# A change to a kernel

A Trainium2 kernel in raw Bass. Each change is traced through the code before it is run; then its result is given, and at the end why.

## The inputs

From the reference program:

~~~python
kernel_name = 'mk_seq_postln_d1_jaxref_r8_0e9e3f'
~~~

The reference program's inputs, by name, type and shape:

~~~text
L0_attn_x: float32 [4, 1024, 256]
L0_attn_Wq: float32 [256, 2048]
L0_attn_Wk: float32 [256, 512]
L0_attn_Wv: float32 [256, 512]
L0_attn_Wo: float32 [2048, 256]
L0_ffn_gate_w: float32 [8, 256]
L0_ffn_w_up: float32 [704, 256]
L0_ffn_w_gate: float32 [704, 256]
L0_ffn_w_down: float32 [256, 704]
L0_ffn_up_A: float32 [8, 16, 256]
L0_ffn_up_B: float32 [8, 704, 16]
L0_ffn_gate_A: float32 [8, 16, 256]
L0_ffn_gate_B: float32 [8, 704, 16]
L0_ffn_down_A: float32 [8, 16, 704]
L0_ffn_down_B: float32 [8, 256, 16]
~~~

## The kernel

This version passes the check below. Parts that the changes do not touch are left out, as marked.

~~~python
from contextlib import ExitStack
from types import SimpleNamespace
import concourse.bass as bass
from concourse import mybir
F32 = mybir.dt.float32
F32R = mybir.dt.float32r
BF16 = mybir.dt.bfloat16
ALU = mybir.AluOpType
ACT = mybir.ActivationFunctionType
AX = mybir.AxisListType
P = 128
D = 256
DC = D // P
B, T = 4, 1024
HEADS, KV, HD, WIN = 16, 4, 128, 64
GT2 = 512
TT2 = GT2 // P
REP = HEADS // KV
GT = 256
GW = GT // WIN
NG = B * T // GT
GPB = T // GT
TT = GT // P
NT = B * T // P
E, R, HID = 8, 16, 704
HC = -(-HID // P)
# ... lines 27 to 30 left out
ER = E * R
FFN_SHAPES = [(DC, HID), (DC, HID), (DC, ER), (DC, ER), (1, HID), (1, HID), (HC, ER), (1, D), (HC, D)]
# ... lines 33 to 36 left out
BIG = 3e38
EPS = 1e-5
HI, LO = 0, 1
# ... lines 40 to 50 left out
def product(eng, out, stationary, moving, chunks, start=True, stop=True):
    last = None
    n = len(chunks) * len(PARTS)
    for k, c in enumerate(chunks):
        for j, (a, b) in enumerate(PARTS):
            m = k * len(PARTS) + j
# ... lines 57 to 62 stand in the diff
    raw_up, raw_gt, raw_up_a, raw_gt_a, raw_up_b, raw_gt_b, raw_down_a, raw_down_b, raw_down = w.raw
    at = [0]
# ... lines 65 to 74 left out
    w.gate = parts(DC, WHOLE)
    w.down = parts(HC, D)
    w.up_a, w.gate_a = parts(DC, ER), parts(DC, ER)
# ... lines 78 to 95 stand in the diff
    top, mask_tok = keep.top, keep.mask_tok
# ... lines 97 to 104 stand in the diff
        n_q, n_k = 2 * DC * HEADS * HD, 2 * DC * KV * HD
        wq_sb, wk_sb, wv_sb = (split_area[:, a:b].rearrange("p (a c n) -> p a c n", a=2, c=DC)
# ... lines 107 to 115 left out
        neg_s = local("neg_s", [P, 2 * GW, P])
        neg_max = local("neg_max", [P, 2 * GW])
        row_sum = local("row_sum", [P, 2 * GW])
# ... lines 119 to 125 stand in the diff
        mean_var = local("mean_var", [P, TT, 2])
        var_eps = local("var_eps", [P, TT])
        minus_half = keep.minus_half
        rstd = local("rstd", [P, TT])
        x1_cur = local("x1_cur", [P, TT, D])
        x1t = local("x1t", [P, DC, GT])
        mask = local("mask", [P, P])
        mask_first = local("mask_first", [P, P])
        mask_table = local("mask_table", [P, NG, WIN])
        logits = local("logits", [P, NT * E])
        same = local("same", [P, NT, E])
# ... lines 137 to 150 stand in the diff
        w_hi, w_lo = sem("w_hi"), sem("w_lo")
        ident_ready, masks_ready, filled = sem("ident_ready"), sem("masks_ready"), sem("filled")
# ... lines 153 to 155 left out
        q_done, q_copied = sem("q_done"), sem("q_copied")
# ... lines 157 to 159 left out
        s_done, max_done, exp_done = sem("s_done"), sem("max_done"), sem("exp_done")
        inv_done, prob_ready = sem("inv_done"), sem("prob_ready")
        pt_done, pt_hi, pt_lo = sem("pt_done"), sem("pt_hi"), sem("pt_lo")
        o_done, o_hi, o_lo = sem("o_done"), sem("o_hi"), sem("o_lo")
        wo_done, y_read = sem("wo_done"), sem("y_read")
        stats_done, mean_done, var_ready, rstd_ready, x1_ready = (
            sem("stats_done"), sem("mean_done"), sem("var_ready"), sem("rstd_ready"), sem("x1_ready"))
        x1t_done, x1t_copied, logit_done, logit_copied = (
# ... lines 168 to 174 stand in the diff
        with nc.Block() as block:
            @block.sync
            def _(sp_):
                def load_x(i):
                    need(sp_, xt_done, i)
                    sp_.dma_start(x_in[:, :, :], x_tiles[i]).then_inc(x_loaded, 16)
                def load_res(i):
                    need(sp_, y_read, i)
                    sp_.dma_start(x_res[:, :, :], x_tiles[i]).then_inc(res_loaded, 16)
                def store_x1(i):
                    sp_.wait_ge(x1_ready, i + 1)
                    sp_.dma_start(x1_tiles[i], x1_cur[:, :, :]).then_inc(x1_stored, 16)
                load_x(0)
                sp_.dma_start(raw_wk, wk.rearrange("(c p) n -> p c n", p=P)).then_inc(wk_loaded, 16)
# ... lines 189 to 194 left out
                sp_.dma_start(gate_sb[:, :, :], gate_wt.rearrange("(c p) n -> p c n", p=P)).then_inc(gate_loaded, 16)
                load_x(1)
                for g in range(KV):
                    sp_.wait_ge(w_lo, AT_WQ[g])
                    sp_.dma_start(raw_wo[g], wo_rows[:, g * REP:(g + 1) * REP, :]).then_inc(wo_loaded[g], 16)
                load_x(2)
                load_res(0)
                sp_.wait_ge(w_lo, AT_WO[-1])
                for out, src in ffn_loads:
                    sp_.dma_start(out, src).then_inc(ffn_loaded, 16)
# ... lines 205 to 208 left out
                for i in (NG - 2, NG - 1):
                    load_res(i)
                    store_x1(i - 1)
# ... lines 212 to 219 stand in the diff
                def then_wait(instruction, count):
                    instruction.then_inc(filled, 1)
                    pool.wait_ge(filled, count)
                then_wait(pool.memset(ident[:, :], 0.0), 1)
# ... lines 224 to 246 left out
                first = mask_table[:, :, :].rearrange("p (b g) k -> p b g k", b=B)[:, :, 0, :]
# ... lines 248 to 251 left out
                pool.memset(v_sb[WIN:P, 0, :, :].bitcast(F32), 0.0).then_inc(carry_zero, 1)
                pool.wait_ge(carry_zero, 2)
                pool.memset(minus_half[:, :], -0.5).then_inc(half_ready, 1)
                pool.wait_ge(half_ready, 1)
                for e in range(E):
                    pool.memset(order[:, e:e + 1], float(E - e)).then_inc(order_ready, 1)
                    pool.wait_ge(order_ready, e + 1)
                pool.memset(keep.ones[:, :], 1.0).then_inc(consts_ready, 1)
                pool.wait_ge(consts_ready, 1)
                pool.tensor_copy(keep.ident_bf[:, :], ident[:, :]).then_inc(consts_ready, 1)
# ... lines 262 to 265 left out
                def rstd_of(i):
                    pool.wait_ge(var_ready, i + 1)
# ... lines 268 to 275 stand in the diff
                    pe.wait_ge(x_loaded, 16 * (i + 1))
# ... lines 277 to 323 left out
                def scores(i, g):
                    s = 4 * i + g
                    for b in range(2):
# ... lines 327 to 332 left out
                        for t in range(4):
                            w, pair = 2 * b + t // 2, t % 2
# ... lines 335 to 385 left out
                def group(i, first, last):
                    for g in range(KV):
                        transpose_prob(i, g)
                        if not (last and g == 3):
                            scores(i + (g + 1) // KV, (g + 1) % KV)
                        if not (last and g >= 2):
                            project_q(i + (g + 2) // KV, (g + 2) % KV)
                        head_out(i, g)
                        if g == 1 and not last:
                            transpose_x(i + 1)
                        if g == 2:
                            if not last:
                                project_k(i + 1)
                                pe.wait_ge(xt_lo, i + 2)
                            if not first:
                                transpose_x1(i - 1)
                        if g == 3:
                            if not last:
                                project_v(i + 1)
                            if not first:
                                gate_logits(i - 1)
                        if not (first and g == 0):
                            project_out(i - (g == 0), (g - 1) % KV)
# ... lines 409 to 415 left out
                group(0, True, False)
                pe.wait_ge(gate_loaded, 16)
# ... lines 418 to 424 stand in the diff
            @block.scalar
# ... lines 426 to 431 stand in the diff
                        act.wait_ge(pt_done, 2 * s + b + 1)
                        need(act, o_done, 2 * s + b - 1)
                        act.activation(pt_sb[:, HI, 2 * b:2 * b + 2, :].rearrange("p w n -> p (w n)"),
                                       po[b][:, :], ACT.Copy).then_inc(pt_hi, 1)
                def exps(i, g, b):
                    s = 4 * i + g
                    act.wait_ge(max_done, 2 * s + b + 1)
                    need(act, pt_done, 2 * s + b - 1)
                    for t in range(4):
                        n, w = 4 * b + t, 2 * b + t // 2
                        out, src = prob[:, n, :], neg_s[:, n, :]
                        if w % 2 == 0:
                            out = out.rearrange("p (a k) -> p a k", a=2)[:, ::-1, :]
                            src = src.rearrange("p (a k) -> p a k", a=2)
# ... lines 446 to 482 left out
                def group(i, first, last):
                    for g in range(KV):
# ... lines 485 to 502 left out
                        if last:
                            if g == 0:
                                act.wait_ge(ffn_loaded, 16 * len(ffn_loads))
                                act.wait_ge(k_done, 2 * NG)
# ... lines 507 to 514 stand in the diff
                def split_q(g):
# ... lines 516 to 518 left out
                act.wait_ge(wk_loaded, 16)
# ... lines 520 to 522 left out
                act.wait_ge(wv_loaded, 16)
# ... lines 524 to 534 left out
                group(0, True, False)
# ... lines 536 to 541 stand in the diff
                def lo_part(out, src, hi):
                    return dve.tensor_tensor(out, src, hi.bitcast(F32), ALU.subtract)
                def stand(n):
                    dve.memset(spare[:, n:n + 1], 0.0)
                def prob_lo(i, g):
                    s = 4 * i + g
                    for b in range(2):
                        dve.wait_ge(pt_hi, 2 * s + b + 1)
                        lo_part(pt_sb[:, LO, 2 * b:2 * b + 2, :].rearrange("p w n -> p (w n)"), po[b][:, :],
                                pt_sb[:, HI, 2 * b:2 * b + 2, :].rearrange("p w n -> p (w n)")).then_inc(pt_lo, 1)
# ... lines 552 to 566 left out
                def normalise(i, g):
                    s = 4 * i + g
                    for b in range(2):
# ... lines 570 to 572 left out
                        tiles = prob[:, 4 * b:4 * b + 4, :]
# ... lines 574 to 632 left out
                def group(i, first, last):
                    for g in range(KV):
# ... lines 635 to 654 left out
                        if g == 3:
                            if not last:
# ... lines 657 to 669 stand in the diff
                step, splits_seen = [0], [0]
                def routed(instruction):
# ... lines 672 to 678 stand in the diff
                        return per_tile.unsqueeze(2).to_broadcast([P, count, E])
# ... lines 680 to 697 stand in the diff
                def split_q(g):
                    cols = slice(g * REP * HD, (g + 1) * REP * HD)
# ... lines 700 to 708 left out
                v_lo_of(0)
# ... lines 710 to 732 stand in the diff
        [product_z, c_rows, gated, mixed_sb] = carve(raw, [(4, GT2), (4, GT2), (2, GT2), (1, GT2)])
# ... lines 734 to 740 stand in the diff
        mask_delta = local("mask_delta", [P, GT2])
        parts = local("parts", [P, 2, 3, 2, GT2], F32R)
# ... lines 743 to 750 left out
        mask_wide = local("mask_wide", [P, 2, TT2, ER], BF16)
# ... lines 752 to 754 left out
        diag = local("diag", [2 * B, 2 * B])
# ... lines 756 to 775 stand in the diff
        part_hi, part_lo, down_done = sem("part_hi"), sem("part_lo"), sem("down_done")
# ... lines 777 to 812 left out
        with nc.Block() as block:
            @block.sync
            def _(sp_):
                def load_x1(n):
                    need(sp_, x1t_done, n)
                    sp_.dma_start(x1_in[:, :, :], x1_tiles[n]).then_inc(x1_loaded, 16)
                def load_res(n):
                    need(sp_, out_read, n)
                    sp_.dma_start(x1_res[:, :, :], x1_tiles[n]).then_inc(res_loaded, 16)
# ... lines 822 to 827 stand in the diff
                    load_x1(n + 1)
# ... lines 829 to 833 left out
                sp_.wait_ge(out_stored, 16 * NG2)
            @block.gpsimd
            def _(pool):
                def widen_masks(n):
                    need(pool, mask_done, n)
                    for k in range(2):
                        src = mask_tok[:, k, :, :].rearrange("p t e -> p (t e)")[:, bass.ds(n * (TT2 * E), TT2 * E)]
                        pool.tensor_copy(mask_wide[:, k, :, :].rearrange("p t (e r) -> p (t e) r", r=R),
                                         src.unsqueeze(2).to_broadcast([P, TT2 * E, R])).then_inc(mask_wide_ready, 1)
# ... lines 843 to 850 left out
                def rstd_of(n):
                    pool.wait_ge(var_ready, n + 1)
                    need(pool, norm_done, n)
                    pool.tensor_tensor(rstd[:, :], var_eps[:, :], minus_half[:, :], ALU.pow).then_inc(rstd_ready, 1)
# ... lines 855 to 859 left out
                def z_delta_lo(n, p):
                    pool.wait_ge(z_hi, 4 * n + 2)
                    pool.tensor_tensor(z_delta[:, p, 0, LO, :], product_z[:, 1, :], z_delta[:, p, 0, HI, :].bitcast(F32),
                                       ALU.subtract).then_inc(z_up_delta_lo, 1)
                def sum_y(n):
                    pool.wait_ge(y_read, 2 * n + 2)
                    pool.tensor_tensor(y_masked[:, 0, :], y_masked[:, 0, :], y_masked[:, 1, :], ALU.add).then_inc(y_summed, 1)
                def group(n, p):
                    first = isinstance(n, int) and n == 0
                    last = isinstance(n, int) and n == NG2 - 1
                    if not first:
                        sum_y(n - 1)
                    if not last:
                        second_mask(n + 1, 1 - p)
                    if not first:
                        rstd_of(n - 1)
                    if not (isinstance(n, int) and n >= NG2 - 2):
                        widen_masks(n + 2)
# ... lines 878 to 884 stand in the diff
                widen_masks(1)
# ... lines 886 to 888 left out
                rstd_of(NG2 - 1)
            @block.tensor
# ... lines 891 to 907 stand in the diff
                        for t in range(TT2):
                            last = pe.transpose(banks[k][:, t * P:(t + 1) * P], c_wide[:, k, t, :], ident[:, :])
                    last.then_inc(c_done, 1)
                def low_rank_in(n, p, k):
# ... lines 912 to 918 stand in the diff
                    slot = {1: c_copied, 2: mask_copied, 3: x1t_lo}.get(j)
                    if slot:
                        pe.wait_ge(slot, 2 * n + 2 if n_is_last(n) else 2 * n + 4)
# ... lines 922 to 935 stand in the diff
                                       lambda a, c: z_first[:, p, k, a, :], (0,), start=False)
# ... lines 937 to 958 left out
                def down(n, j):
                    u = HC * n + j
                    if j == 0:
# ... lines 962 to 967 stand in the diff
                                            lambda a, rows: parts[rows, j % 2, 2, a, t * P:(t + 1) * P],
                                            lambda a, rows: down_sb[rows, a, j, :], j, weights_first=False,
# ... lines 970 to 978 left out
                def group(n, p):
                    first = isinstance(n, int) and n == 0
                    last = n_is_last(n)
# ... lines 982 to 987 stand in the diff
                            if j == 0:
                                turn_weights(n + 1, pair[1])
                            elif j == 1:
                                turn_masks(n + 1)
                            elif j == 2:
                                turn_x1(n + 1)
                            elif j >= HC - 2:
                                low_rank_in(n + 1, 1 - p, j - (HC - 2))
                        if j > 0 or not first:
                            before = (n, j - 1) if j > 0 else (n - 1, HC - 1)
                            down_low_rank(*before)
                            if j == 1:
                                if not first:
                                    fold(n - 1)
                                delta(n, p, j)
# ... lines 1003 to 1020 stand in the diff
                fold(NG2 - 1)
            @block.scalar
            def _(act):
# ... lines 1024 to 1037 stand in the diff
                        act.activation(c_rows[:, 2 * p + k, :], banks[k][:, :], ACT.Copy).then_inc(c_copied, 1)
                def z_hi_of(n, p, which, k):
                    act.wait_ge(z_masked, 4 * n + 2 * k + which + 1)
                    act.activation((z_first, z_delta)[which][:, p, k, HI, :], product_z[:, 2 * k + which, :], ACT.Copy).then_inc(z_hi, 1)
# ... lines 1042 to 1051 left out
                def part_hi_of(n, j, k):
# ... lines 1053 to 1059 left out
                    act.activation(parts[rows, j % 2, k, HI, :], gated[rows, k, :] if k < 2 else mixed_sb[rows, 0, :],
                                   ACT.Copy).then_inc(part_hi, 1)
                def y_hi_of(n):
                    act.wait_ge(y_summed, n + 1)
                    need(act, fold_done, n)
                    act.activation(y_parts[:, HI, :], y_masked[:, 0, :], ACT.Copy).then_inc(y_hi, 1)
                def group(n, p):
                    first = isinstance(n, int) and n == 0
# ... lines 1068 to 1073 stand in the diff
                            elif j == 1:
                                copy_masks(n + 1, 1 - p)
                            elif j == 2:
                                turned_hi(n + 1, 1 - p)
                        part_hi_of(n, j, 0)
                        if j >= HC - 2 and not last:
                            z_hi_of(n + 1, 1 - p, 0, j - (HC - 2))
                        silu(n, j, 1)
                        part_hi_of(n, j, 1)
                        part_hi_of(n, j, 2)
                        if j == HC - 2 and not last:
                            z_hi_of(n + 1, 1 - p, 1, 0)
                        if j == 0 and not first:
# ... lines 1087 to 1100 stand in the diff
            def _(dve):
                def lo_part(out_, src, hi):
                    return dve.tensor_tensor(out_, src, hi.bitcast(F32), ALU.subtract)
# ... lines 1104 to 1110 stand in the diff
                        need(dve, z_gate_delta_lo, n)
                        need(dve, z_up_delta_lo, n)
                    for which in range(2):
                        m = mask_rows[:, p, 0, :] if which == 0 else mask_delta[:, :]
                        dve.tensor_tensor(product_z[:, 2 * k + which, :], z_bank[k][:, :], m, ALU.mult).then_inc(z_masked, 1)
                def z_lo_of(n, p, which, k):
                    dve.wait_ge(z_hi, 4 * n + 2 * k + which + 1)
                    both = (z_first, z_delta)[which][:, p, k, :, :]
                    done = z_gate_delta_lo if which == 1 else z_lo
                    lo_part(both[:, LO, :], product_z[:, 2 * k + which, :], both[:, HI, :]).then_inc(done, 1)
                def gate(n, j, k):
# ... lines 1122 to 1124 left out
                    dve.tensor_tensor(gated[rows, k, :], gated[rows, k, :], sums(j)[1], ALU.mult).then_inc(gate_done, 1)
# ... lines 1126 to 1180 left out
                def group(n, p):
                    first = isinstance(n, int) and n == 0
# ... lines 1183 to 1211 left out
                def softmax_step(instruction):
                    step[0] += 1
                    instruction.then_inc(soft, 1)
                    dve.wait_ge(soft, step[0])
                by_seq = top[:, :, :].rearrange("p k (b t) -> p (k b) t", t=TPB)
                softmax_step(dve.tensor_reduce(tile_max[:, :], by_seq, AX.X, ALU.max))
# ... lines 1218 to 1239 stand in the diff
                add_out(NG2 - 1)
                norm_stats(NG2 - 1)
                norm_apply(NG2 - 1)
def build(nc, x, wq, wk, wv, wo, gate_wt, w_up, w_gate, w_down, up_a, up_b, gate_a, gate_b, down_a, down_b, out):
    x1_dram = nc.dram_tensor("x1_dram", [B * T, D], F32, kind="Internal").ap()
    with ExitStack() as ctx:
        def sem(name):
            return ctx.enter_context(nc.semaphore(name))
        def sbuf(name, shape, dt=F32):
            return ctx.enter_context(nc.sbuf_tensor(name, shape, dt))
        keep = SimpleNamespace(
            ident=sbuf("ident", [P, P]), ident_bf=sbuf("ident_bf", [P, P], BF16), ones=sbuf("ones", [P, P]),
# ... lines 1252 to 1258 stand in the diff
        def by_rows(w):
# ... lines 1260 to 1268 left out
        attention_phase(nc, sem, raw, split_area, experts, x, wq, wk, wv, wo, gate_wt, ffn_loads, x1_dram, keep)
        expert_phase(nc, sem, raw, experts, x1_dram, out, keep)
# ... lines 1271 to 1294 left out
~~~

## The check

Each version is built for the chip and then run in the instruction-level simulator with its race detector on. The run must end, and the outputs must be finite and agree with the reference within bounds. A version can fail by a data race, a semaphore race, a deadlock, NaN or inf, wrong values, a read of memory that it has not written, or a refusal by the build. The simulator fills memory that was never written with NaN and refuses most reads of bytes that still belong to an earlier tile.

## Change 1, to the kernel above

~~~diff
--- before.py
+++ after.py
@@ -57,6 +57,19 @@
             last = eng.matmul(out, stationary(a, c), moving(b, c), start=start and m == 0,
                               stop=stop and m == n - 1, skip_group_check=True)
     return last
+def turn_tiles(pe, banks, tokens, ident):
+    last = None
+    for c in range(DC):
+        for t in range(TT2):
+            last = pe.transpose(banks[c][:, t * P:(t + 1) * P], tokens[:, t, c * P:(c + 1) * P], ident[:, :])
+    return last
+def turn_mask_tiles(pe, banks, mask_wide, ident_bf):
+    last = None
+    for k in range(2):
+        for t in range(TT2):
+            last = pe.matmul(banks[k][:, t * P:(t + 1) * P], mask_wide[:, k, t, :], ident_bf[:, :],
+                             start=True, stop=True)
+    return last
 def expert_weights(raw, split_area, up_b, gate_b):
     w = SimpleNamespace()
     w.raw = carve(raw, FFN_SHAPES)
@@ -78,18 +91,21 @@
     w.down_a = parts(HC, ER)
     w.down_b = parts(D)
     w.up_b, w.gate_b = up_b, gate_b
+    start = sum(a * b for a, b in FFN_SHAPES[0:2])
+    w.first_mask_wide = raw[:, start:start + 2 * DC * ER].bitcast(BF16).rearrange("p (k t n) -> p k t n", k=2, t=TT2)
     whole, last_gate, last_up = slice(0, WHOLE), slice(WHOLE, WHOLE + HLAST), slice(WHOLE + HLAST, HPAD)
     tail = slice(WHOLE, HID)
     w.pads = [up_b[:, :, last_gate], gate_b[:, :, last_up]]
     w.splits = [
         [(lambda a: w.up_a[:, a, :, :], raw_up_a), (lambda a: w.gate_a[:, a, :, :], raw_gt_a),
-         (lambda a: w.up_b[:, a, whole], raw_up_b[:, 0, whole])],
-        [(lambda a: w.up_b[:, a, last_up], raw_up_b[:, 0, tail]), (lambda a: w.gate_b[:, a, 0:HID], raw_gt_b[:, 0, :]),
-         (lambda a: w.down_a[:, a, :, :], raw_down_a), (lambda a: w.down_b[:, a, :], raw_down_b[:, 0, :])],
+         (lambda a: w.up_b[:, a, whole], raw_up_b[:, 0, whole]), (lambda a: w.up_b[:, a, last_up], raw_up_b[:, 0, tail])],
+        [(lambda a: w.gate_b[:, a, 0:HID], raw_gt_b[:, 0, :]), (lambda a: w.down_a[:, a, :, :], raw_down_a),
+         (lambda a: w.down_b[:, a, :], raw_down_b[:, 0, :])],
         [(lambda a: w.up[:, a, :, whole], raw_up[:, :, whole]), (lambda a: w.up[:, a, :, last_up], raw_up[:, :, tail]),
          (lambda a: w.up[:, a, :, last_gate], raw_gt[:, :, tail])],
-        [(lambda a: w.gate[:, a, :, :], raw_gt[:, :, whole]), (lambda a: w.down[:, a, :, :], raw_down)],
+        [(lambda a: w.gate[:, a, :, :], raw_gt[:, :, whole])],
     ]
+    w.raw_down = raw_down
     return w
 def attention_phase(nc, sem, raw, split_area, experts, x, wq, wk, wv, wo, gate_wt, ffn_loads, x1_dram, keep):
     ident, ffn_loaded = keep.ident, keep.ffn_loaded
@@ -97,8 +113,6 @@
     with ExitStack() as ctx:
         def local(name, shape, dt=F32):
             return ctx.enter_context(nc.sbuf_tensor("attn_" + name, shape, dt))
-        def bank(name):
-            return ctx.enter_context(nc.psum_tensor("attn_" + name, [P, 512], F32))
         raw_wq = [carve(raw[:, g * RQ:], [(DC, REP * HD)])[0] for g in range(KV)]
         raw_wo = [carve(raw[:, g * RQ:], [(REP, D)])[0] for g in range(KV)]
         raw_wk, raw_wv = carve(raw[:, KV * RQ:], [(DC, KV * HD), (DC, KV * HD)])
@@ -119,7 +133,8 @@
         spare = local("spare", [P, 2 * KV + 1])
         row_inv = local("row_inv", [P, 2 * GW])
         prob = local("prob", [P, 2 * GW, P])
-        pt_sb = local("pt_sb", [P, 2, GW, REP * WIN], F32R)
+        pt_sb = keep.turned[:, :, :].rearrange("p a (w n) -> p a w n", w=GW)
+        x1t_first = keep.turned[:, :, :].rearrange("p a (c n) -> p a c n", c=DC)
         o_sb = local("o_sb", [P, 2, 2, TT, REP, P], F32R)
         summed = local("summed", [P, TT, D])
         stats = local("stats", [P, TT, 6])
@@ -137,14 +152,14 @@
         order = local("order", [P, E])
         chosen = local("chosen", [P, 2, NT, E])
         key = local("key", [P, NT])
-        qp = [bank("qp0"), bank("qp1")]
-        sp = [bank("sp0"), bank("sp1")]
-        po = [bank("po0"), bank("po1")]
-        yp = bank("yp")
-        mp = bank("mp")
+        qp = keep.banks[0:2]
+        sp = keep.banks[2:4]
+        po = keep.banks[4:6]
+        yp = keep.banks[6]
+        mp = keep.banks[7]
         x_loaded, res_loaded = sem("x_loaded"), sem("res_loaded")
-        wk_loaded, wv_loaded, gate_loaded, x1_stored = (
-            sem("wk_loaded"), sem("wv_loaded"), sem("gate_loaded"), sem("x1_stored"))
+        wk_loaded, wv_loaded, gate_loaded = sem("wk_loaded"), sem("wv_loaded"), sem("gate_loaded")
+        x1_stored = keep.x1_stored
         wq_loaded = [sem(f"wq_loaded{g}") for g in range(KV)]
         wo_loaded = [sem(f"wo_loaded{g}") for g in range(KV)]
         AT_WK, AT_WQ, AT_WV, AT_WO = 1, (2, 4, 5, 6), 3, (7, 8, 9, 10)
@@ -168,7 +183,8 @@
             sem("x1t_done"), sem("x1t_copied"), sem("logit_done"), sem("logit_copied"))
         mask_set = sem("mask_set")
         order_ready, consts_ready = sem("order_ready"), sem("consts_ready")
-        route = sem("route")
+        route, ROUTED_EARLY = sem("route"), 13
+        EARLY = (NG - 3) * TT
         e_hi, e_lo = sem("e_hi"), sem("e_lo")
         x_tiles = x.rearrange("(n t p) d -> n p t d", t=TT, p=P)
         x1_tiles = x1_dram.rearrange("(n t p) d -> n p t d", t=TT, p=P)
@@ -212,8 +228,6 @@
                 sp_.dma_start(keep.x1_in[:, :, :], x1_dram.rearrange("(n t p) d -> n p t d", t=TT2, p=P)[0])\
                     .then_inc(keep.x1_loaded, 16)
                 store_x1(NG - 1)
-                sp_.wait_ge(x1_stored, 16 * NG)
-                sp_.wait_ge(keep.x1_loaded, 16)
                 sp_.wait_ge(ffn_loaded, 16 * len(ffn_loads))
             @block.gpsimd
             def _(pool):
@@ -268,8 +282,15 @@
                     need(pool, x1_ready, i)
                     pool.tensor_tensor(rstd[:, :], var_eps[:, :], minus_half[:, 0:TT], ALU.pow).then_inc(rstd_ready, 1)
                 rstd_of(0)
-                with pool.Fori(1, NG) as i:
+                with pool.Fori(1, NG - 1) as i:
                     rstd_of(i)
+                pool.wait_ge(route, ROUTED_EARLY)
+                pool.wait_ge(e_lo, 2)
+                for k in range(2):
+                    src = mask_tok[:, k, 0:TT2, :].rearrange("p t e -> p (t e)")
+                    pool.tensor_copy(experts.first_mask_wide[:, k, :, :].rearrange("p t (e r) -> p (t e) r", r=R),
+                                     src.unsqueeze(2).to_broadcast([P, TT2 * E, R])).then_inc(keep.mask_wide_ready, 1)
+                rstd_of(NG - 1)
             @block.tensor
             def _(pe):
                 def transpose_x(i):
@@ -418,7 +439,18 @@
                 with pe.Fori(1, NG - 1) as i:
                     group(i, False, False)
                 group(NG - 1, False, True)
+                pe.wait_ge(keep.x1_loaded, 16)
+                pe.wait_ge(q_copied, 8 * NG)
+                turn_tiles(pe, qp, keep.x1_in, ident).then_inc(keep.x1t_done, 1)
                 project_out(NG - 1, KV - 1)
+                pe.wait_ge(keep.x1t_lo, 2)
+                pe.wait_ge(e_lo, 2)
+                pe.wait_ge(max_done, 8 * NG)
+                for bank, w in ((qp[1], experts.up_a), (sp[1], experts.gate_a)):
+                    product(pe, bank[:, :], lambda a, c: w[:, a, c, :],
+                            lambda a, c: x1t_first[:, a, c, :], range(DC)).then_inc(keep.z_done, 1)
+                pe.wait_ge(keep.mask_wide_ready, 2)
+                turn_mask_tiles(pe, (qp[0], po[1]), experts.first_mask_wide, keep.ident_bf).then_inc(keep.mask_done, 1)
                 pe.wait_ge(logit_copied, NG - 1)
                 transpose_x1(NG - 1)
                 gate_logits(NG - 1)
@@ -426,6 +458,9 @@
             def _(act):
                 def split_hi(out, raw):
                     act.activation(out, raw, ACT.Copy).then_inc(w_hi, 1)
+                def split_experts(g):
+                    for out, src in experts.splits[g]:
+                        act.activation(out(HI), src, ACT.Copy).then_inc(e_hi, 1)
                 def prob_hi(i, g):
                     s = 4 * i + g
                     for b in range(2):
@@ -507,8 +542,8 @@
                                 act.wait_ge(v_done, 2 * NG)
                             if g == 2:
                                 act.wait_ge(q_done, 8 * NG)
-                            for out, src in experts.splits[g]:
-                                act.activation(out(HI), src, ACT.Copy).then_inc(e_hi, 1)
+                            if g < KV - 1:
+                                split_experts(g)
                         if first:
                             act.wait_ge(wo_loaded[g], 16)
                             split_hi(wo_sb[:, HI, g * REP:(g + 1) * REP, :], raw_wo[g])
@@ -536,6 +571,11 @@
                 with act.Fori(1, NG - 1) as i:
                     group(i, False, False)
                 group(NG - 1, False, True)
+                act.wait_ge(o_done, 8 * NG)
+                act.wait_ge(keep.x1t_done, 1)
+                for c in range(DC):
+                    act.activation(x1t_first[:, HI, c, :], qp[c][:, :], ACT.Copy).then_inc(keep.x1t_hi, 1)
+                split_experts(KV - 1)
                 copy_x1t(NG - 1)
             @block.vector
             def _(dve):
@@ -657,13 +697,10 @@
                                 v_lo_of(i + 1)
                             if not first:
                                 copy_logits(i - 1)
-                        if last:
-                            if g == 0:
-                                select(0, (NG - 2) * TT)
-                            for out, src in experts.splits[g]:
-                                splits_seen[0] += 1
-                                dve.wait_ge(e_hi, splits_seen[0])
-                                lo_part(out(LO), src, out(HI)).then_inc(e_lo, 1)
+                        if isinstance(i, int) and i == NG - 2 and g in (0, 2):
+                            select(g // 2, 0, EARLY)
+                        if last and g < KV - 1:
+                            split_experts(g)
                         if first:
                             heads = slice(g * REP, (g + 1) * REP)
                             split_lo(wo_sb[:, LO, heads, :], raw_wo[g], wo_sb[:, HI, heads, :], AT_WO[g])
@@ -672,7 +709,7 @@
                     step[0] += 1
                     instruction.then_inc(route, 1)
                     dve.wait_ge(route, step[0])
-                def select(first_tile, end_tile):
+                def select(k, first_tile, end_tile):
                     tiles = slice(first_tile, end_tile)
                     count = end_tile - first_tile
                     def wide(per_tile):
@@ -680,18 +717,23 @@
                     every = logits[:, :].rearrange("p (t e) -> p t e", e=E)[:, tiles, :]
                     orders = order[:, :].unsqueeze(1).to_broadcast([P, count, E])
                     eq = same[:, tiles, :]
-                    for k in range(2):
-                        if k == 1:
-                            routed(dve.scalar_tensor_tensor(out=every, in0=chosen[:, 0, tiles, :], scalar=-BIG, in1=every,
-                                                            op0=ALU.mult, op1=ALU.add))
-                        routed(dve.tensor_reduce(top[:, k, tiles], every, AX.X, ALU.max))
-                        routed(dve.tensor_tensor(eq, every, wide(top[:, k, tiles]), ALU.is_equal))
-                        routed(dve.tensor_tensor(eq, eq, orders, ALU.mult))
-                        routed(dve.tensor_reduce(key[:, tiles], eq, AX.X, ALU.max))
-                        routed(dve.tensor_tensor(chosen[:, k, tiles, :], eq, wide(key[:, tiles]), ALU.is_equal))
-                    dve.tensor_scalar(mask_tok[:, 0, tiles, :], chosen[:, 0, tiles, :], 2.0, None, ALU.mult)
-                    routed(dve.tensor_tensor(eq, chosen[:, 1, tiles, :], chosen[:, 0, tiles, :], ALU.subtract))
-                    routed(dve.tensor_scalar(mask_tok[:, 1, tiles, :], eq, 2.0, None, ALU.mult))
+                    if k == 1:
+                        routed(dve.scalar_tensor_tensor(out=every, in0=chosen[:, 0, tiles, :], scalar=-BIG, in1=every,
+                                                        op0=ALU.mult, op1=ALU.add))
+                    routed(dve.tensor_reduce(top[:, k, tiles], every, AX.X, ALU.max))
+                    routed(dve.tensor_tensor(eq, every, wide(top[:, k, tiles]), ALU.is_equal))
+                    routed(dve.tensor_tensor(eq, eq, orders, ALU.mult))
+                    routed(dve.tensor_reduce(key[:, tiles], eq, AX.X, ALU.max))
+                    routed(dve.tensor_tensor(chosen[:, k, tiles, :], eq, wide(key[:, tiles]), ALU.is_equal))
+                    if k == 1:
+                        dve.tensor_scalar(mask_tok[:, 0, tiles, :], chosen[:, 0, tiles, :], 2.0, None, ALU.mult)
+                        routed(dve.tensor_tensor(eq, chosen[:, 1, tiles, :], chosen[:, 0, tiles, :], ALU.subtract))
+                        routed(dve.tensor_scalar(mask_tok[:, 1, tiles, :], eq, 2.0, None, ALU.mult))
+                def split_experts(g):
+                    for out, src in experts.splits[g]:
+                        splits_seen[0] += 1
+                        dve.wait_ge(e_hi, splits_seen[0])
+                        lo_part(out(LO), src, out(HI)).then_inc(e_lo, 1)
                 def split_lo(out, raw, hi, n):
                     dve.wait_ge(w_hi, n)
                     lo_part(out, raw, hi).then_inc(w_lo, 1)
@@ -710,23 +752,27 @@
                 split_q(2)
                 split_q(3)
                 group(0, True, False)
-                with dve.Fori(1, NG - 1) as i:
+                with dve.Fori(1, NG - 2) as i:
                     group(i, False, False)
                 dve.wait_ge(order_ready, E)
+                group(NG - 2, False, False)
                 group(NG - 1, False, True)
+                for c in range(DC):
+                    dve.wait_ge(keep.x1t_hi, c + 1)
+                    lo_part(x1t_first[:, LO, c, :], qp[c][:, :], x1t_first[:, HI, c, :]).then_inc(keep.x1t_lo, 1)
                 norm_stats(NG - 1)
                 norm_apply(NG - 1)
+                split_experts(KV - 1)
                 copy_logits(NG - 1)
                 dve.wait_ge(logit_copied, NG)
-                select((NG - 2) * TT, NT)
+                select(0, EARLY, NT)
+                select(1, EARLY, NT)
 def expert_phase(nc, sem, raw, experts, x1_dram, out, keep):
     NG2 = B * T // GT2
     TPB = T // P
     with ExitStack() as ctx:
         def local(name, shape, dt=F32):
             return ctx.enter_context(nc.sbuf_tensor("ffn_" + name, shape, dt))
-        def bank(name):
-            return ctx.enter_context(nc.psum_tensor("ffn_" + name, [P, 512], F32))
         up_sb, gt_sb, down_sb = experts.up, experts.gate, experts.down
         up_a_sb, gt_a_sb, down_a_sb = experts.up_a, experts.gate_a, experts.down_a
         up_b_sb, gt_b_sb, down_b_sb = experts.up_b, experts.gate_b, experts.down_b
@@ -734,7 +780,7 @@
         ident, x1_in, x1_loaded, top, mask_tok = keep.ident, keep.x1_in, keep.x1_loaded, keep.top, keep.mask_tok
         minus_half, ident_bf, ones = keep.minus_half, keep.ident_bf, keep.ones
         x1_res = local("x1_res", [P, TT2, D])
-        x1t = local("x1t", [P, 2, 2, DC, GT2], F32R)
+        x1t = [keep.turned[:, :, :].rearrange("p a (c n) -> p a c n", c=DC), local("x1t", [P, 2, DC, GT2], F32R)]
         z_first = local("z_first", [P, 2, 2, 2, GT2], F32R)
         z_delta = local("z_delta", [P, 2, 2, 2, GT2], F32R)
         mask_rows = local("mask_rows", [P, 2, 2, GT2])
@@ -756,20 +802,24 @@
         tile_sum = local("tile_sum", [P, 2 * B])
         seq_inv = local("seq_inv", [P, 2 * B])
         weight = local("weight", [P, 2, NT])
-        pair = [(bank("u0"), bank("g0")), (bank("u1"), bank("g1"))]
+        banks = keep.banks
+        pair = [(banks[2], banks[3]), (banks[0], banks[1])]
         z_bank = [pair[1][1], pair[0][1]]
-        yb = [bank("y0"), bank("y1")]
-        ob = [bank("out0"), bank("out1")]
+        yb = banks[4:6]
+        ob = banks[6:8]
         res_loaded, out_stored = sem("res_loaded2"), sem("out_stored")
+        down_hi, down_lo = sem("down_hi"), sem("down_lo")
         soft = sem("soft")
         max_turned, max_spread, exp_done, sum_spread = (
             sem("max_turned"), sem("max_spread"), sem("exp_done2"), sem("sum_spread"))
         weight_ready = sem("weight_ready")
-        mask_wide_ready, c_wide_ready = sem("mask_wide_ready"), sem("c_wide_ready")
-        x1t_done, x1t_hi, x1t_lo = sem("x1t_done2"), sem("x1t_hi"), sem("x1t_lo")
-        mask_done, mask_copied, second_ready = sem("mask_done"), sem("mask_copied"), sem("second_ready")
+        mask_wide_ready, c_wide_ready = keep.mask_wide_ready, sem("c_wide_ready")
+        x1t_done, x1t_hi, x1t_lo = keep.x1t_done, keep.x1t_hi, keep.x1t_lo
+        mask_done = keep.mask_done
+        mask_copied, second_ready = sem("mask_copied"), sem("second_ready")
         c_done, c_copied = sem("c_done"), sem("c_copied")
-        z_done, z_masked, z_hi, z_lo = sem("z_done"), sem("z_masked"), sem("z_hi"), sem("z_lo")
+        z_done = keep.z_done
+        z_masked, z_hi, z_lo = sem("z_masked"), sem("z_hi"), sem("z_lo")
         z_up_delta_lo, z_gate_delta_lo = sem("z_up_delta_lo"), sem("z_gate_delta_lo")
         base_done, delta_done, silu_done = sem("base_done"), sem("delta_done"), sem("silu_done")
         gate_done, scale_done, mix_done = sem("gate_done"), sem("scale_done"), sem("mix_done")
@@ -822,6 +872,7 @@
                 def store(n):
                     sp_.wait_ge(norm_done, n + 1)
                     sp_.dma_start(out_tiles[n], summed[:, :, :]).then_inc(out_stored, 16)
+                sp_.wait_ge(keep.x1_stored, 16 * NG)
                 load_x1(1)
                 load_res(0)
                 with sp_.Fori(1, NG2 - 1) as n:
@@ -878,7 +929,6 @@
                         widen_weights(n + 2)
                     if not last:
                         z_delta_lo(n + 1, 1 - p)
-                widen_masks(0)
                 widen_weights(0)
                 z_delta_lo(0, 0)
                 widen_weights(1)
@@ -891,17 +941,10 @@
             def _(pe):
                 def turn_x1(n):
                     pe.wait_ge(x1_loaded, 16 * (n + 1))
-                    for c in range(DC):
-                        for t in range(TT2):
-                            last = pe.transpose(pair[1][c][:, t * P:(t + 1) * P], x1_in[:, t, c * P:(c + 1) * P], ident[:, :])
-                    last.then_inc(x1t_done, 1)
+                    turn_tiles(pe, pair[1], x1_in, ident).then_inc(x1t_done, 1)
                 def turn_masks(n):
                     pe.wait_ge(mask_wide_ready, 2 * n + 2)
-                    for k in range(2):
-                        for t in range(TT2):
-                            last = pe.matmul(pair[0][k][:, t * P:(t + 1) * P], mask_wide[:, k, t, :], ident_bf[:, :],
-                                             start=True, stop=True)
-                    last.then_inc(mask_done, 1)
+                    turn_mask_tiles(pe, pair[0], mask_wide, ident_bf).then_inc(mask_done, 1)
                 def turn_weights(n, banks):
                     pe.wait_ge(c_wide_ready, 2 * n + 2)
                     for k in range(2):
@@ -912,7 +955,7 @@
                     pe.wait_ge(x1t_lo, 2 * n + 2)
                     w = (up_a_sb, gt_a_sb)[k]
                     product(pe, z_bank[k][:, :], lambda a, c: w[:, a, c, :],
-                            lambda a, c: x1t[:, p, a, c, :], range(DC)).then_inc(z_done, 1)
+                            lambda a, c: x1t[p][:, a, c, :], range(DC)).then_inc(z_done, 1)
                 def base(n, p, j):
                     u = HC * n + j
                     need(pe, gate_done, 2 * u - 2)
@@ -922,14 +965,14 @@
                     cols = slice(j * P, (j + 1) * P)
                     if j == HC - 1:
                         product(pe, pair[j % 2][0][:, :], lambda a, c: up_sb[:, a, c, cols],
-                                lambda a, c: x1t[:, p, a, c, :], range(DC), stop=False)
+                                lambda a, c: x1t[p][:, a, c, :], range(DC), stop=False)
                     for k, (w, wb) in enumerate(((up_sb, up_b_sb), (gt_sb, gt_b_sb))):
                         bank_ = pair[j % 2][0 if j == HC - 1 else k]
                         if j == 0 and k == 1:
                             pe.wait_ge(z_masked, 4 * n + 4)
                         if j < HC - 1:
                             product(pe, bank_[:, :], lambda a, c: w[:, a, c, cols],
-                                    lambda a, c: x1t[:, p, a, c, :], range(DC), stop=False)
+                                    lambda a, c: x1t[p][:, a, c, :], range(DC), stop=False)
                         if j == 0:
                             pe.wait_ge(z_lo, 2 * n + k + 1)
                         last = product(pe, bank_[:, :], lambda a, c: wb[:, a, cols],
@@ -962,6 +1005,8 @@
                         need(pe, out_read, n)
                         if isinstance(n, int) and n == 0:
                             pe.wait_ge(c_copied, 2)
+                        if isinstance(n, int) and n == 0:
+                            pe.wait_ge(down_lo, 1)
                     pe.wait_ge(part_lo, 3 * u + 3)
                     for t in range(TT2):
                         last = down_product(pe, ob[t // 2][:, (t % 2) * D:(t % 2 + 1) * D],
@@ -982,6 +1027,8 @@
                     for j in range(HC):
                         u = HC * n + j
                         base(n, p, j)
+                        if j == 0 and first:
+                            turn_weights(0, ob)
                         if not last:
                             if j != 3:
                                 need(pe, gate_done, 2 * u)
@@ -1003,18 +1050,12 @@
                             down(*before)
                         if j != 1:
                             delta(n, p, j)
-                turn_x1(0)
                 pe.wait_ge(soft, 1)
                 pe.transpose(ob[0][0:2 * B, 0:P], tile_max[:, :], ident[:, :]).then_inc(max_turned, 1)
                 pe.wait_ge(soft, 3)
                 pe.matmul(ob[0][:, 128:128 + 2 * B], ones[0:2 * B, :], diag[:, :], start=True, stop=True).then_inc(max_spread, 1)
-                turn_masks(0)
-                low_rank_in(0, 0, 0)
                 pe.wait_ge(soft, 5)
                 pe.matmul(ob[1][:, 0:2 * B], ones[:, :], tile_sum[:, :], start=True, stop=True).then_inc(sum_spread, 1)
-                pe.wait_ge(mask_copied, 2)
-                low_rank_in(0, 0, 1)
-                turn_weights(0, ob)
                 each_group(pe, group)
                 down_low_rank(NG2 - 1, HC - 1)
                 down(NG2 - 1, HC - 1)
@@ -1024,14 +1065,14 @@
                 def turned_hi(n, p):
                     for c in range(DC):
                         act.wait_ge(x1t_done, n + 1)
-                        act.activation(x1t[:, p, HI, c, :], pair[1][c][:, :], ACT.Copy).then_inc(x1t_hi, 1)
-                def copy_masks(n, p):
+                        act.activation(x1t[p][:, HI, c, :], pair[1][c][:, :], ACT.Copy).then_inc(x1t_hi, 1)
+                def copy_masks(n, p, banks=pair[0]):
                     act.wait_ge(mask_done, n + 1)
                     need(act, y_read, 2 * n - 2)
-                    act.activation(mask_rows[:, p, 0, :], pair[0][0][:, :], ACT.Copy).then_inc(mask_copied, 1)
+                    act.activation(mask_rows[:, p, 0, :], banks[0][:, :], ACT.Copy).then_inc(mask_copied, 1)
                     need(act, z_masked, 4 * n)
                     need(act, second_ready, n)
-                    act.activation(mask_delta[:, :], pair[0][1][:, :], ACT.Copy).then_inc(mask_copied, 1)
+                    act.activation(mask_delta[:, :], banks[1][:, :], ACT.Copy).then_inc(mask_copied, 1)
                 def copy_weights(n, p, banks):
                     act.wait_ge(c_done, n + 1)
                     for k in range(2):
@@ -1068,6 +1109,8 @@
                     last = isinstance(n, int) and n == NG2 - 1
                     for j in range(HC):
                         silu(n, j, 0)
+                        if j == 0 and first:
+                            copy_weights(0, 0, ob)
                         if not last:
                             if j == 0:
                                 copy_weights(n + 1, 1 - p, pair[1])
@@ -1087,14 +1130,13 @@
                             y_hi_of(n - 1)
                         if j == HC - 1 and not last:
                             z_hi_of(n + 1, 1 - p, 1, 1)
-                turned_hi(0, 0)
-                act.wait_ge(soft, 4)
-                act.activation(top[:, :, :], top[:, :, :], ACT.Exp).then_inc(exp_done, 1)
-                copy_masks(0, 0)
+                copy_masks(0, 0, (pair[1][0], yb[1]))
                 for k in range(2):
                     for which in range(2):
                         z_hi_of(0, 0, which, k)
-                copy_weights(0, 0, ob)
+                act.wait_ge(soft, 4)
+                act.activation(top[:, :, :], top[:, :, :], ACT.Exp).then_inc(exp_done, 1)
+                act.activation(down_sb[:, HI, :, :], experts.raw_down, ACT.Copy).then_inc(down_hi, 1)
                 each_group(act, group)
                 y_hi_of(NG2 - 1)
             @block.vector
@@ -1104,7 +1146,7 @@
                 def turned_lo(n, p):
                     for c in range(DC):
                         dve.wait_ge(x1t_hi, 2 * n + c + 1)
-                        lo_part(x1t[:, p, LO, c, :], pair[1][c][:, :], x1t[:, p, HI, c, :]).then_inc(x1t_lo, 1)
+                        lo_part(x1t[p][:, LO, c, :], pair[1][c][:, :], x1t[p][:, HI, c, :]).then_inc(x1t_lo, 1)
                 def mask_z(n, p, k):
                     dve.wait_ge(z_done, 2 * n + k + 1)
                     if k == 0:
@@ -1218,22 +1260,23 @@
                 dve.wait_ge(max_turned, 1)
                 softmax_step(dve.tensor_reduce(seq_max[:, :], ob[0][0:2 * B, 0:P], AX.X, ALU.max))
                 softmax_step(dve.tensor_scalar(diag[:, :], ident[0:2 * B, 0:2 * B], seq_max[:, 0:1], None, ALU.mult))
-                turned_lo(0, 0)
+                dve.wait_ge(mask_copied, 2)
+                mask_z(0, 0, 0)
                 dve.wait_ge(max_spread, 1)
                 softmax_step(dve.tensor_tensor(by_seq, by_seq, ob[0][:, 128:128 + 2 * B].unsqueeze(2).to_broadcast([P, 2 * B, TPB]),
                                                ALU.subtract))
+                mask_z(0, 0, 1)
                 dve.wait_ge(exp_done, 1)
                 softmax_step(dve.tensor_reduce(tile_sum[:, :], by_seq, AX.X, ALU.add))
+                z_lo_of(0, 0, 0, 0)
                 dve.wait_ge(sum_spread, 1)
                 softmax_step(dve.reciprocal(seq_inv[:, :], ob[1][:, 0:2 * B]))
                 dve.tensor_tensor(weight[:, :, :].rearrange("p k (b t) -> p (k b) t", t=TPB), by_seq,
                                   seq_inv[:, :].unsqueeze(2).to_broadcast([P, 2 * B, TPB]), ALU.mult).then_inc(weight_ready, 1)
-                dve.wait_ge(mask_copied, 2)
-                mask_z(0, 0, 0)
-                z_lo_of(0, 0, 0, 0)
-                mask_z(0, 0, 1)
                 z_lo_of(0, 0, 0, 1)
                 z_lo_of(0, 0, 1, 1)
+                dve.wait_ge(down_hi, 1)
+                lo_part(down_sb[:, LO, :, :], experts.raw_down, down_sb[:, HI, :, :]).then_inc(down_lo, 1)
                 each_group(dve, group)
                 mask_y(NG2 - 1, 1)
                 y_lo_of(NG2 - 1)
@@ -1252,7 +1295,11 @@
             minus_half=sbuf("minus_half", [P, TT2]), x1_in=sbuf("x1_in", [P, TT2, D]),
             top=sbuf("top", [P, 2, NT]),
             mask_tok=sbuf("mask_tok", [P, 2, NT, E], BF16),
-            ffn_loaded=sem("ffn_loaded"), x1_loaded=sem("x1_loaded2"))
+            turned=sbuf("turned", [P, 2, DC * GT2], F32R),
+            banks=[ctx.enter_context(nc.psum_tensor(f"bank{k}", [P, 512], F32)) for k in range(8)],
+            ffn_loaded=sem("ffn_loaded"), x1_loaded=sem("x1_loaded2"), x1_stored=sem("x1_stored"),
+            x1t_done=sem("x1t_done2"), x1t_hi=sem("x1t_hi"), x1t_lo=sem("x1t_lo"), z_done=sem("z_done"),
+            mask_wide_ready=sem("mask_wide_ready"), mask_done=sem("mask_done"))
         raw = sbuf("raw", [P, RAW])
         split_area = sbuf("split_area", [P, 2 * DC * (HEADS + 2 * KV) * HD], F32R)
         experts = expert_weights(raw, split_area, sbuf("up_b_sb", [P, 2, HPAD], F32R), sbuf("gt_b_sb", [P, 2, HPAD], F32R))
~~~

### Trace

1. Hunks in order.
 - `turn_tiles` and `turn_mask_tiles` become shared helpers.
 - `experts.first_mask_wide` is laid over `raw`. `w.splits` is regrouped and `raw_down` leaves it.
 - `pt_sb` and `x1t_first` become views of `keep.turned`. The attention banks become `keep.banks`: qp=0,1, sp=2,3, po=4,5, yp=6, mp=7.
 - The sync block drops its end waits on `x1_stored` and `x1_loaded`.
 - Pool widens the masks of group 0 in the first block. PE turns x1 tile 0, does both low-rank products and turns the masks there. ACT and DVE split x1t there.
 - `select` is cut by k and placed in group NG-2.
 - Expert phase: `pair`=(2,3),(0,1), `yb`=4,5, `ob`=6,7. The setup is removed or moved, and the down split is done there.

2. Does `first_mask_wide` cover bytes still needed? `start` = 2·(2·704) = 2816 words. Its length of 512 words is 1024 bf16 = 2·4·128. `raw_up` is 0–1408, `raw_gt` 1408–2816, `raw_up_a` and `raw_gt_a` 2816–3328. Only the last two are overwritten. Pool's `pool.wait_ge(e_lo, 2)` follows the first two entries of `splits[0]`, which are exactly those. Each lo follows its `e_hi`, so ACT's reads are finished too.

3. Is `raw_down` intact in the second block? Adding on: `raw_up_b` to 4032, `raw_gt_b` to 4736, `raw_down_a` (6·128) to 5504, `raw_down_b` to 5760, so `raw_down` is 5760–7296. The expert carve is 2048+2048+1024+512 = 5632 words. This assumes that `carve`, whose body is left out, packs in order. There is no overlap. `ffn_loaded` is still awaited in the first block.

4. Regrouped splits: the moved `up_b` tail goes to the separate tensor `up_b_sb`. `down_a` and `down_b` stay at g=1; `up` stays at g=2 behind `q_done`; `gate` is later than before. ACT and DVE run 0,1,2 and then `split_experts(KV - 1)`, so `splits_seen` keeps step with `e_hi`.

5. Is `ROUTED_EARLY` = 13 right? k=0 gives 5 steps; k=1 gives 1+5+2 = 8. The sum is 13. The unsignalled write of `mask_tok[:, 0]` stands before two signalled instructions on DVE. The Trainium skill's PSUM page says the VectorE queue is strict FIFO, and its Vector page says a held next operation waits for earlier ones. In addition, the last routed instruction issues only after a wait on its predecessor, so the earlier write is two completed operations back.

6. Logits for the early select: NG=16 and EARLY = 13·2 = 26 tiles, groups 0–12. `copy_logits(12)` runs at g=3 of group 13; `select(0, 0, EARLY)` runs at g=0 of group 14. The older code had the same distance (group 13's copy in group 14, select in group 15 at g=0), with the same g=0 body between. `copy_logits(13)` writes tiles 26–27, outside the range. `dve.wait_ge(order_ready, E)` now precedes group 14. The final selects cover tiles 26–31 after `logit_copied` reaches 16.

7. `turned`: `pt_sb` needs 2·4·256 = 2048 words, and x1t the same. Who may still read pt when x1t is written? `act.wait_ge(o_done, 8 * NG)` waits for 128 increments, matching the 2·s+b numbering (s up to 63). DVE's lo writes follow `x1t_hi`. This is ordered.

8. Banks 0 and 1: the turn waits `q_copied` 8·NG. Its increments are not printed; `q_done` uses the same total, and two banks per (i, g) give 128. Nothing printed contradicts it. The products go to bank 1 and bank 3 after `x1t_lo` 2 and `max_done` 128; these are the later `z_bank[0]` and `z_bank[1]`. Masks go to banks 0 and 5. Bank 0 was read by the splits before `x1t_lo` 2. Bank 5 was last read by `out_hi`/`out_lo`, whose output feeds `project_out`. `copy_masks` is given `(pair[1][0], yb[1])`, which is banks 0 and 5.

9. Deadlock at the end of block one? PE needs `x1_loaded`; sync has passed `store_x1(14)` and `load_res(15)`, neither of which requires `project_out(15, 3)`. ACT then splits, DVE follows, and PE has meanwhile issued `project_out(15, 3)`, whose o parts were already made inside the groups. Pool waits for route 13 (group 14) and `e_lo` 2 (group 15, g=0), both before `var_ready` 16, then does `rstd_of(15)`. `rstd_of(14)` is still in the loop ahead of these. No cycle shows.

10. Second-block start. DVE: soft 1, 2, 3, then mask_z k=0, soft 4, mask_z k=1, then `exp_done`. ACT does its four `z_hi_of` first, needing `z_masked` 4, which DVE issues before waiting for `exp_done`. Then Exp waits soft 4. No cycle. PE reaches `sum_spread` before `base(0, 0, 0)`; base needs `z_masked` 4 and `z_lo` 2, both available without `c_done`. `turn_weights(0, ob)` then waits `c_wide_ready`, which descends from `weight_ready`, itself after the reciprocal's read of bank 7. ACT runs `silu(0, 0, 0)` and then `copy_weights(0, 0, ob)`, in agreement.

11. Bank reuse there: banks 0 and 1 are next written by `turn_weights(1, pair[1])`, after PE has passed `z_masked` 4, which follows `mask_copied` 2. That also covers bank 5. The first `down` waits `c_copied` 2 before writing `ob`, and `down_lo` 1 before reading the split. One DVE increment suffices, since the lo operation follows `down_hi`.

12. Counters carried over: `x1t_done` 1, `x1t_hi` 2, `x1t_lo` 2, `z_done` 2, `mask_wide_ready` 2, `mask_done` 1 all equal the n=0 contributions removed from block two. `load_x1(1)` needs `x1t_done` 1, so `x1_in` is not overwritten early. In DRAM, the new `sp_.wait_ge(keep.x1_stored, 16 * NG)` stands before the first later read of x1.

13. A remaining question: `store_x1(NG - 1)` reads `x1_cur`, an attention-local tensor, and its completion is no longer awaited before block one ends. Could expert locals take those bytes and be written early, for instance by `widen_masks(1)`? Only sync waits for `x1_stored` to reach 16 · NG. Printed shapes put `x1_cur` late in the attention allocations (after `prob`, 4 KiB, and `o_sb`, 16 KiB, plus unseen weights and q/k/v buffers), but several shapes in both phases are left out, so the addresses cannot be formed. Large expert buffers such as `z_first`, `z_delta` and `parts` lie low, and output buffers are ordered through later loads. An overlap with `mask_wide` or small softmax tiles stays possible; it is not shown.

14. Forecast: counts, banks and overlays agree. The riskiest new access is the reuse of attention memory under the unfinished last x1 store, closed for DRAM by `sp_.wait_ge(keep.x1_stored, 16 * NG)` but for SBUF only by unseen placement. If it fails, a data race comes first. A pass is the more likely outcome.

Verdict before the run: it passes the check (chance of passing: 66 in 100).

### Result

The version failed with a data race.

~~~text
RaceCondition: Single-core race (core 0)
WRITE(ffn_c_wide) without proper synchronization with prior op READ(attn_x1_cur) that updates x1_stored to 256, but this WRITE only waited on x1_stored >= 240. The prior op is SDMA packets on HWDGE queue of SP (qSPDynamicHW) engines 0,1,2,3,4,5,6,7,8,9,10,11,12,13,14,15 (#72 on engine 0).
Prior Instruction I-126 :  SP DMACopy wait:S[x1_ready]>=16 out=[dt.float32@x1_dram_set+983040:[[256, 128], [32768, 2], [1, 256]]] in=[dt.float32@attn_x1_cur_set:[[512, 128], [256, 2], [1, 256]]] queue=qSPDynamicHW mode=Copy oob_is_err=True cce_op=AluOpType.bypass single_packet=False ant_dge_precooked=True  update:S[x1_stored]+=16
Current Instruction I-3028 :  PL TensorCopy wait:S[weight_ready]>=1 out=[dt.float32@ffn_c_wide_set:[[1024, 128], [1, 512]]] in=[dt.float32@ffn_weight_set:[[64, 128], [1, 4], [0, 128]]]  update:S[c_wide_ready]++1
~~~

## Trying a fix

Step 13 found this fault: `store_x1(NG - 1)` raises `x1_stored` to 256 while Pool's `ffn_c_wide` write is covered only to 240. Restoring sync's end wait protects every later tensor over `attn_x1_cur`, on every engine; a wait before `widen_weights(0)` would protect one.

~~~diff
--- before.py
+++ after.py
@@ -229,4 +229,5 @@
                     .then_inc(keep.x1_loaded, 16)
                 store_x1(NG - 1)
+                sp_.wait_ge(x1_stored, 16 * NG)
                 sp_.wait_ge(ffn_loaded, 16 * len(ffn_loads))
             @block.gpsimd
~~~

All 16 stores add 16 each, so sync waits for 256 before the block ends, and every expert write comes after the last read of `x1_cur`. The store depends on `x1_ready` 16, which needs nothing later from sync, so no deadlock arises. The wait in the expert phase becomes redundant but harmless. A second fault in the moved setup or in a left-out line could still show; a pass is likelier. Chance of passing: 84 in 100.

The patched version passed the check.

The pass confirms that a full `x1_stored` count before the block ends removes the race; the patched version was not run on a chip. It cures the fault but adds more order than needed: all engines wait for the last store, so its overlap with expert setup is given up. "would protect one" is false if read as one tensor: a Pool wait before `widen_weights(0)` also covers Pool's later writes.

## Why change 1 failed

The rule that decides the case is that a compute engine may rewrite memory only after the DMA reading it has finished, and the Trainium skill's DMA page says that only the full semaphore count means that all data has landed. `x1_cur` comes from `local(...)` on the attention phase's `ExitStack`, so expert tensors can take its bytes. Before the change, the end wait on sync kept the first block open until the last store had finished. On a chip nothing orders the pair, but the write follows the whole softmax chain, so whether a stored row would ever be damaged is unclear (not run).

The trace in hindsight. Step 13 went wrong in its weighing. It named the right store, source tensor and removed wait, then set them aside: "an overlap with `mask_wide` or small softmax tiles stays possible; it is not shown". It guessed that the large buffers "lie low" and that "output buffers are ordered through later loads". The first rests only on the order of declaration. For the second, sync's printed wait stands before `load_x1(1)` and `load_res(0)`, but the waits that would tie the output writes to those loads are left out, and `ffn_c_wide` waits on neither load.

The printed code gave the stronger reading. The expert locals printed up to `parts` alone come to 78 KiB, and more are declared after them, so `x1_cur` could well share bytes with some expert local. Pool's `widen_weights(0)` has no printed tie to the last store.

Step 13's "Only sync waits for `x1_stored`" rests on left-out lines. The order up to the fifteenth store did reach Pool, but the message does not say through which engine's wait. Step 14 admitted that the SBUF side rested on "unseen placement", which is not a closing line, yet forecast a pass.

To carry over. When a change removes an end-of-phase wait on a DMA, check the lifetime of the SBUF tensor that DMA reads as well as its DRAM target. If the tensor is phase-local, every compute engine that may write the freed bytes needs an order after the end of that DMA's read, as the full semaphore count gives. A DMA that writes them needs it too, except where each of its writes follows the read in the same ring.
